# A change to a kernel

A Trainium2 kernel in raw Bass. Each change is traced through the code before it is run; then its result is given, and at the end why.

## The inputs

From the reference program:

~~~python
kernel_name = 'mk_metaformer_d2_conv_nchw1024_r4_f7f9a3'
~~~

The reference program's inputs, by name, type and shape:

~~~text
x: float32 [32, 256, 14, 14]
L0_conv_c1_centroids: float32 [64, 16, 4]
L0_conv_c1_lut: float32 [64, 16, 64]
L0_conv_c1_invt: float32 []
L0_conv_c2_centroids: float32 [64, 16, 9]
L0_conv_c2_lut: float32 [64, 16, 64]
L0_conv_c2_invt: float32 []
L0_conv_c3_centroids: float32 [16, 16, 4]
L0_conv_c3_lut: float32 [16, 16, 256]
L0_conv_c3_invt: float32 []
L0_conv_bn1_g: float32 [64]
L0_conv_bn1_b: float32 [64]
L0_conv_bn2_g: float32 [64]
L0_conv_bn2_b: float32 [64]
L0_conv_bn3_g: float32 [256]
L0_conv_bn3_b: float32 [256]
L0_ffn_router_w: float32 [32, 256]
L0_ffn_expert_weights: float32 [32, 256, 256]
L1_conv_W1: float32 [8, 16, 256]
L1_conv_b1: float32 [8, 16]
L1_conv_W2: float32 [8, 256, 16]
L1_conv_b2: float32 [8, 256]
L1_conv_Wg: float32 [8, 256]
L1_conv_bg: float32 [8]
L1_ffn_Wm: float32 [256, 256]
L1_ffn_bm: float32 [256]
L1_ffn_expert_emb: float32 [32, 16]
L1_ffn_W1: float32 [16, 32, 128]
L1_ffn_b1: float32 [16, 128]
L1_ffn_W2: float32 [16, 128, 32]
L1_ffn_b2: float32 [16, 32]
L1_ffn_Wo: float32 [256, 256]
L1_ffn_bo: float32 [256]
~~~

## The kernel

This version passes the check below. Parts that the changes do not touch are left out, as marked.

~~~python
from contextlib import ExitStack
import concourse.bass as bass
from concourse import mybir
F32 = mybir.dt.float32
F32R = mybir.dt.float32r
U32 = mybir.dt.uint32
ALU = mybir.AluOpType
ACT = mybir.ActivationFunctionType
AX = mybir.AxisListType
B, C, HH = 32, 256, 14
HW = HH * HH
IMGS = 2
# ... lines 13 to 15 left out
NSUB = CH // SUB
PADW = 16
PADHW = PADW * PADW
WID = 64
KC = 16
E0 = 32
NH, NE, HD, HID = 8, 16, 32, 128
NEG = -3.0e38
EPS_LN_C, EPS_LN_T = 1e-6, 1e-5
def wait(eng, sem, value):
    if not (isinstance(value, int) and value <= 0):
        eng.wait_ge(sem, value)
def staged(eng, front, back, count=T, slots=1, late=None):
# ... lines 29 to 46 left out
def build(nc, x, c1T, c2T, c3T, invts, lut1, lut2, lut3, bn1, bn2, bn3, routerT, w_moe,
          se_w1T, se_b1, se_w2T, se_b2, se_wgT, se_bg, wm, bm, emb, w1, b1, w2, b2, wo, bo, out):
    with ExitStack() as ctx:
        def sb(name, shape, dt=F32):
            return ctx.enter_context(nc.sbuf_tensor(name, shape, dt))
        def sem(name):
            return nc.alloc_semaphore(name=name)
# ... lines 54 to 61 left out
        V = sb("V", [128, 2, T, CH])
        BIG = sb("BIG", [128, E0 * 2 * C])
        OUT = BIG[:, 0:2 * T * CH].rearrange("p (h t c) -> p h t c", h=2, t=T)
        YS = sb("YS", [128, T, 2, IMGS])
        xv = sb("xv", [128, 2, 2, 2, CH])
        xs, vv = xv[:, 0], xv[:, 1]
        sq = sb("sq", [128, 2, CH])
        rs = sb("rs", [128, CH])
        ex = sb("ex", [128, 2, CH])
# ... lines 71 to 111 left out
        psN = ps_ctx.enter_context(nc.psum_tensor("psN", [128, 2, 512], F32))
# ... lines 113 to 120 left out
        xg_d = nc.dram_tensor("xg_d", [TILES * ROWS, C], F32)
        zeros = ex[:].rearrange("p h c -> p (h c)")[:, 0:ZF]
        s_zero, s_zf = sem("s_zero"), sem("s_zf")
        ypad_d = nc.dram_tensor("ypad_d", [WID, B * PADHW + 64], F32)
        x_v = x.rearrange("(t b) (h p) w -> t p h b w", b=IMGS, h=2)
        out_v = out.rearrange("(t b) (h p) w -> t p h b w", b=IMGS, h=2)
        s_const = sem("s_const")
        s_go = sem("s_go")
# ... lines 129 to 135 left out
        def dma_x(eng, t, n, u, free, need, landed):
            wait(eng, free, need)
            for h in range(2):
                src = x_v[t:t + 1] if isinstance(t, int) else x_v[bass.ds(t, 1)]
                eng.dma_start(xs[:, u, h].rearrange("p (b w) -> p b w", b=IMGS),
                              src[0, :, h]).then_inc(landed[u], 16)
        s_set = sem("s_set")
        s_iota = sem("s_iota")
        s_inv, s_cen = sem("s_inv"), [sem(f"s_cen{i}") for i in range(3)]
        s_lut = [sem(f"s_lut{i}") for i in range(3)]
# ... lines 146 to 228 left out
        def constants_dve_late(eng):
            eng.tensor_tensor(mask4c[:], mask4[:, 0:16], mask4[:, 16:32], ALU.add)
# ... lines 231 to 236 left out
            eng.tensor_scalar(lows[:], lows[:], -1.0, 1.0, ALU.mult, ALU.add)
            eng.tensor_scalar(in8[:, 0:1], in8[:, 1:2], -1.0, 1.0, ALU.mult, ALU.add).then_inc(s_set, 1)
# ... lines 239 to 245 left out
        class Centroids:
            def __init__(self, sb2, name, which, KP, blocks, per, groups, mask, bank):
# ... lines 248 to 258 left out
                self.small, self.w, self.cs, self.hi, self.ind = (sem(f"{name}_{x}") for x in ("small", "w", "cs", "hi", "ind"))
# ... lines 260 to 272 left out
            def sums(self, eng):
                eng.wait_ge(self.w, 1)
                for q in range(4):
                    if self.which == 0:
                        src = self.cb[:, :, 8 * q:8 * q + 8].rearrange("p b a k -> p b (a k)")
                    elif self.which == 1:
                        src = self.cb[:, q::4].rearrange("p b a k -> p b (a k)")
                    else:
                        src = self.cb[0:64, 0, q % 2 * 8:q % 2 * 8 + 8].rearrange("p a k -> p (a k)")
                    mm = eng.matmul(self.ps, row_pair[0:min(self.KP, 64) if self.which == 2 else self.KP, q], src,
                                    start=(q == 0), stop=(q == 3))
                mm.then_inc(self.cs, 1)
            def indices(self, eng):
                ps = self.ps.rearrange("p (g c) -> p g c", g=self.groups)
                eng.wait_ge(self.cs, 1)
                eng.tensor_copy(self.c_hi, ps).then_inc(self.hi, 1)
                eng.wait_ge(self.hi, 1)
                eng.tensor_tensor(self.c_lo, ps, self.c_hi.bitcast(F32), ALU.subtract).then_inc(self.hi, 1)
                eng.scalar_tensor_tensor(out=self.c_tm, in0=self.c_hi.bitcast(F32), scalar=row16[:, 0:1],
                                         in1=b_sel[:, 0:self.groups], op0=ALU.mult, op1=ALU.add).then_inc(self.hi, 1)
                eng.wait_ge(self.hi, 3)
                eng.scalar_tensor_tensor(out=self.ind_w[:], in0=self.c_lo, scalar=row17[:, 0:1],
                                         in1=self.c_tm, op0=ALU.mult, op1=ALU.add).then_inc(self.ind, 1)
        class Norm:
            def __init__(self, name, eps, bank=None):
                self.eps = eps
                self.bank = psM[:] if bank is None else bank
                self.mean, self.dev, self.sqr, self.var, self.log, self.rstd, self.done = (
                    sem(f"{name}_{x}") for x in ("mean", "dev", "sqr", "var", "log", "rstd", "done"))
            def pe_mean(self, eng, t, src):
                for h in range(2):
                    m = eng.matmul(self.bank[:, 0:CH], mean_w[:], src[:, h], start=(h == 0), stop=(h == 1))
                m.then_inc(self.mean, 1)
            def dve_dev(self, eng, t, src, dst):
                wait_alone(eng, self.mean, t + 1)
                eng.tensor_tensor(dst, src, self.bank[:, 0:CH].unsqueeze(1).to_broadcast([128, 2, CH]),
# ... lines 309 to 323 left out
            def dve_norm(self, eng, t, d, dst):
                wait_alone(eng, self.rstd, t + 1)
                return eng.tensor_tensor(dst, d, rs[:].unsqueeze(1).to_broadcast([128, 2, CH]), ALU.mult)
        def bn_coefs(name, halves, P, gb):
            s = sem(f"{name}_bn")
# ... lines 329 to 353 left out
        def amm8(name, first, KP, which, lut_s, blocks, mask, Y, SR):
            per = 64 // blocks
            with phase() as c2:
# ... lines 357 to 372 left out
                else:
# ... lines 374 to 377 left out
                    at8 = xv[:].rearrange("p a u h c -> p (a u h) c")
                S = {x: sem(f"{name}_{x}") for x in (
                    "wr", "one", "full", "frow", "xsum", "mean", "dev", "sqr", "sqs", "var", "ln", "rstd", "nrm", "vr", "nsc", "max",
                    "tr", "nmt", "sc", "exp", "z", "lz", "rec", "bc", "mul", "look", "lut", "out", "st")}
                ld = [sem(f"{name}_ld{u}") for u in range(3)]
                def live(c):
                    return 0 <= c < T
                with nc.Block() as block:
                    def tap_load(eng, t, taps):
                        for tap in taps:
                            off = (tap // 3) * PADW + tap % 3
                            src = ypad_d.ap()[:, off:off + B * PADHW].rearrange("(g c) (t r) -> t c g r", g=8, r=IMGS * PADHW)
                            eng.dma_start(pat[t % 3][tap:tap + 64:9].rearrange("p g b r -> p g (b r)")[:, :, 0:PADHW + HH * PADW],
                                          src[t][:, :, 0:PADHW + HH * PADW]).then_inc(ld[t % 3], 16)
# ... lines 392 to 417 left out
                    def _(eng):
# ... lines 419 to 429 left out
                        for s in range(T):
                            if first:
# ... lines 432 to 434 left out
                                eng.tensor_tensor(xh[:], xs[:, u, 0], xs[:, u, 1], ALU.add).then_inc(S["xsum"], 1)
# ... lines 436 to 439 left out
                                eng.tensor_tensor(qh[:], sq[:, 0], sq[:, 1], ALU.add).then_inc(S["sqs"], 1)
# ... lines 441 to 452 left out
                    def _(eng):
                        def scores(m, r):
# ... lines 455 to 463 left out
                            for i, j in enumerate(ROUNDS[r]):
                                if first:
                                    p = 32 * (j % 4)
                                    w_ = wb[p:p + 32, j // 4].rearrange("p a k -> p (a k)")[:, (j % 4) * 128:(j % 4) * 128 + 128]
                                    src = V[p:p + 32, j // 4, m]
                                else:
                                    w_ = wb[:, j].rearrange("p a k -> p (a k)")
                                    src = pat[m % 3][:, j].rearrange("p b (r w) -> p b r w", w=PADW)[:, :, 0:HH, 0:HH]
                                eng.matmul(ps4[:, i, 0:CH], w_, src, start=True, stop=False)
# ... lines 473 to 586 left out
                    def _(eng):
                        def negmax(f, sub):
                            if sub == 0:
                                wait(eng, S["tr"], f)
                            for bank in range(2):
                                wait(eng, S["nsc"], (f * NSUB + sub) * 2 + bank + 1)
                                if first:
                                    dst = nm[0:SR, sub, 64 * bank:64 * bank + 64].rearrange("p (q x) -> p q x", x=32)[:, :, 0:16]
                                    dst = dst.rearrange("p q (h c) -> p h q c", h=2)
                                    src = psN[0:SR, bank].rearrange("p (h q c k) -> p h q c k", h=2, q=2, k=KC)
                                else:
                                    dst = nm[0:SR, sub].rearrange("p (q x) -> p q x", x=32)[:, :, 8 * bank:8 * bank + 8]
                                    src = psN[0:SR, bank].rearrange("p (q c k) -> p q c k", q=4, k=KC)
                                eng.tensor_reduce(dst, src, AX.X, ALU.max, negate=True).then_inc(S["max"], 1)
# ... lines 601 to 647 left out
                    def _(eng):
# ... lines 649 to 657 left out
                        for s in range(T + 4):
# ... lines 659 to 682 left out
                            if live(f):
                                wait(eng, S["tr"], f + 1)
                                if first:
                                    src, dst = psN[:, 0, 0:CH], nmT[:]
                                else:
                                    src = psN[:, 0, 0:NSUB * SR].rearrange("p (r w) -> p r w", w=PADW)[:, :, 0:HH]
                                    dst = nmT[:].rearrange("p (r w) -> p r w", w=HH)
                                eng.activation(dst, src, ACT.Copy).then_inc(S["nmt"], 1)
# ... lines 691 to 693 left out
        def bn_pairs(name, gb):
            s = sem(f"{name}_bn")
            with nc.Block() as block:
# ... lines 697 to 701 left out
                def _(eng):
# ... lines 703 to 707 left out
                    eng.scalar_tensor_tensor(out=bnt[:, 1:2], in0=bnt[:, 0:1], scalar=bnt[:, 0:1], in1=aggr[:, 1, 1:2],
                                             op0=ALU.mult, op1=ALU.add).then_inc(s, 1)
# ... lines 710 to 727 left out
        s_pad0, s_pad, s_padst = sem("s_pad0"), sem("s_pad"), [sem(f"s_padst{q}") for q in range(PQ)]
# ... lines 729 to 731 left out
        def pad_store(eng, quarters):
            dst = ypad_d.ap()[:, 0:B * PADHW].rearrange("c (t b r) -> b c t r", b=IMGS, r=PADHW)
            for q in quarters:
                eng.wait_ge(s_pad, q + 1)
                ts = slice(CUTS[q], CUTS[q + 1])
                for b in range(IMGS):
                    eng.dma_start(dst[b][:, ts], ypad[64 * b:64 * b + 64, ts].rearrange("p t r w -> p t (r w)")).then_inc(s_padst[q], 16)
# ... lines 739 to 754 left out
        with phase() as c2:
# ... lines 756 to 768 left out
            S = {x: sem(f"c_{x}") for x in (
# ... lines 770 to 892 left out
                def _(eng):
                    for s in range(T + 4):
                        n, f, m, l = s, s - 1, s - 2, s - 3
                        if live(m):
                            wait(eng, S["sc"], m + 1)
                            wait(eng, S["mul"], m - 1)
                            eng.activation(exs[:, m % 2], ps4[:, :, 0:HALF], ACT.Exp).then_inc(S["exp"], 1)
                        if live(n):
                            wait(eng, S["sc"], n - 2)
                            wait(eng, S["yr"], n - 2)
                            eng.activation(y[:, n % 3], YB[:, n], ACT.Relu, bias=bnb[:, 0:1], scale=bns[:, 0:1]).then_inc(S["y"], 1)
                        if live(l - 1):
                            wait(eng, S["lut"], l)
                            eng.activation(OUT[:, :, l - 1], psMO[:, :, 0:CH], ACT.Copy).then_inc(S["out"], 1)
                        if live(f):
                            wait(eng, S["tr"], f + 1)
                            eng.activation(nmT[:], psN[:, 0, 0:CH], ACT.Copy).then_inc(S["nmt"], 1)
                        if live(m):
                            wait(eng, S["z"], m + 1)
                            eng.activation(rzb[:], psN[:, 1, 0:HALF], ACT.Ln).then_inc(S["lz"], 1)
                            wait(eng, S["lz"], m + 1)
                            eng.activation(rzb[:], rzb[:], ACT.Exp, scale=-1.0).then_inc(S["rec"], 1)
# ... lines 915 to 926 stand in the diff
        bo_s = sb("bo_s", [128, 2])
        foldm = sb("fold", [128, HD])
        rs16 = sb("rs16", [SUB, 6, NSUB * NH])
        rev16 = sb("rev16", [SUB, NE])
        rev_i = sb("rev_i", [SUB, NE], U32)
        wts = sb("wts", [128, CH])
        d_ctx = phase()
        def sbd(name, shape, dt=F32):
            return d_ctx.enter_context(nc.sbuf_tensor(name, shape, dt))
        w_moe_s = BIG
        SLOT = sbd("SLOT", [SUB, NT, 2], U32)
        P12 = sbd("P12", [SUB, NT, 2])
        EID = sbd("EID", [1, TILES], U32)
        GC = 2
        NGR = T // GC
        GS = GC * NSUB
        XB = 5
        r_ctx = ExitStack()
        def sbr(name, shape, dt=F32):
            return r_ctx.enter_context(nc.sbuf_tensor(name, shape, dt))
        router_s = sbr("router_s", [128, 2, E0])
        before = sbr("before", [SUB, SUB])
# ... lines 949 to 973 left out
        D = {k: sem(f"d_{k}") for k in ("w", "set", "const", "pre", "relu", "x1", "mean", "dev", "sqr", "var", "log", "rstd", "nrm",
                                        "tr", "lgd", "ev", "dl", "exp", "top", "e2", "mask", "tot", "rank", "rhsn", "nb", "rhsv", "rows",
                                        "rowv", "slot", "own", "eid", "chain", "wm")}
        d_ld = [sem(f"d_ld{u}") for u in range(2)]
        d_sc = [sem(f"d_sc{b}") for b in range(XB)]
        def freed_by(e):
            last = 0
            for h in range(2):
                lo, hi = max(512 * e, T * CH * h), min(512 * e + 512, T * CH * (h + 1))
                if lo < hi:
                    last = max(last, (hi - 1 - T * CH * h) // CH + 1)
            return last
        def of_chunk(t):
            return V[:, :, t]
        with nc.Block() as block:
# ... lines 989 to 1006 left out
            def _(eng):
                eng.memset(before[:], 1.0).then_inc(D["set"], 1)
# ... lines 1009 to 1012 left out
                eng.memset(owned[:], 0.0).then_inc(D["set"], 1)
                eng.wait_ge(D["set"], 2)
                eng.affine_select(out=before[:], in_=before[:], compare_op=ALU.is_ge, fill=0.0, base=-1,
                                  pattern=[[1, SUB]], channel_multiplier=-1).then_inc(D["set"], 1)
# ... lines 1017 to 1019 left out
                eng.wait_ge(D["set"], 3)
# ... lines 1021 to 1033 left out
            def _(eng):
# ... lines 1035 to 1041 left out
                def residual_in(t):
                    for h in range(2):
                        m = eng.scalar_tensor_tensor(out=pre[t % 2][:, h], in0=OUT[:, h, t], scalar=bns[:, h:h + 1],
                                                     in1=V[:, h, t], op0=ALU.mult, op1=ALU.add)
                    m.then_inc(D["pre"], 1)
                def residual(t):
                    wait(eng, d_ld[t % 2], (t // 2 + 1) * 32)
                    wait(eng, D["relu"], t + 1)
                    eng.tensor_tensor(of_chunk(t), xs[:, t % 2], pre[t % 2], ALU.add).then_inc(D["x1"], 1)
# ... lines 1051 to 1061 left out
                def best(g):
# ... lines 1063 to 1072 left out
                    step(eng.scalar_tensor_tensor(out=sc2[:], in0=MK[:, 0], scalar=NEG, in1=dl[:], op0=ALU.mult, op1=ALU.add))
                def second_best(g):
# ... lines 1075 to 1082 left out
                    eng.tensor_tensor(MS[:], MK[:, 0], MK[:, 1], ALU.add).then_inc(D["mask"], 1)
                def grow(g):
                    old, new = st[:, g % 2], st[:, (g + 1) % 2]
                    eng.tensor_tensor(vec[:, 0:1], old[:, 0:1], old[:, 2:3], ALU.add)
                    eng.scalar_tensor_tensor(out=vec[:, 1:2], in0=old[:, 1:2], scalar=float(ROWS), in1=old[:, 2:3],
                                             op0=ALU.mult, op1=ALU.add)
                    wait(eng, D["tot"], g + 1)
                    step(eng.tensor_tensor(new[:, 0:1], old[:, 0:1], tot_ps, ALU.add))
                    step(eng.tensor_scalar(col[:, 0:1], new[:, 0:1], 1.0 / ROWS, (ROWS - 1) / (2.0 * ROWS), ALU.mult, ALU.add))
                    step(eng.tensor_scalar(col[:, 1:2], col[:, 0:1], 8388608.0, None, ALU.add))
                    step(eng.tensor_scalar(new[:, 1:2], col[:, 1:2], -8388608.0, None, ALU.add))
                    step(eng.tensor_tensor(col[:, 2:3], new[:, 1:2], old[:, 1:2], ALU.subtract))
                    eng.tensor_scalar(rhs_n[:], before[0:E0, 0:E0], col[:, 2:3], old[:, 1:2], ALU.mult, ALU.add).then_inc(D["rhsn"], 1)
                def place(g):
# ... lines 1097 to 1103 left out
                    step(eng.tensor_tensor(col[:, 4:5], col[:, 3:4], col[:, 2:3], ALU.add))
                    step(eng.scalar_tensor_tensor(out=col[:, 6:7], in0=col[:, 2:3], scalar=1.0, in1=vec[:, 2:3],
                                                  op0=ALU.min, op1=ALU.mult))
                    step(eng.tensor_tensor(new[:, 2:3], old[:, 2:3], col[:, 6:7], ALU.add))
                def slots(g):
# ... lines 1109 to 1115 left out
                    step(eng.tensor_tensor(am[:], am[:], pos, ALU.add))
                    step(eng.tensor_tensor(MM[:], MK[:], am[:].unsqueeze(1).to_broadcast([SUB, 2, GS, E0]), ALU.mult))
                    step(eng.tensor_reduce(sl[:], MM[:], AX.X, ALU.add))
                    part = slice(g * GS, (g + 1) * GS)
                    eng.tensor_copy(SLOT[:, part].rearrange("p s j -> p j s"), sl[:]).then_inc(D["slot"], 1)
                def shares(g):
# ... lines 1122 to 1124 left out
                    step(eng.tensor_reduce(mx[:, 4], exa[:], AX.X, ALU.add))
                    step(eng.reciprocal(P12[:, part, 0], mx[:, 4]))
                    eng.tensor_tensor(P12[:, part, 1], mx[:, 5], P12[:, part, 0], ALU.mult)
                    step(eng.scalar_tensor_tensor(out=owned[:], in0=tiles_f[:], scalar=col[:, 3:4], in1=owned[:],
                                                  op0=ALU.is_lt, op1=ALU.add))
                    step(eng.scalar_tensor_tensor(out=owned[:], in0=tiles_f[:], scalar=col[:, 4:5], in1=owned[:],
                                                  op0=ALU.is_ge, op1=ALU.add))
# ... lines 1132 to 1155 left out
                eng.tensor_scalar(owned[:], owned[:], -1.0, float(NGR), ALU.mult, ALU.add).then_inc(D["own"], 1)
# ... lines 1157 to 1204 left out
            def _(eng):
# ... lines 1206 to 1217 left out
                def turn(f, half):
                    if half == 0:
# ... lines 1220 to 1223 left out
                    for k in (2 * half, 2 * half + 1):
# ... lines 1225 to 1234 left out
                    if half == 1:
# ... lines 1236 to 1278 left out
        X = {k: sem(f"x_{k}") for k in ("tr", "ev", "mm", "y")}
        x_ld = [sem(f"x_ld{u}") for u in range(2)]
        x_st = [sem(f"x_st{u}") for u in range(2)]
# ... lines 1282 to 1284 left out
        yr = [b[:].rearrange("p h c -> p (h c)")[:, 0:2 * C] for b in (ex, sq)]
# ... lines 1286 to 1348 left out
        UT = 256
        NTOK = B * HW
# ... lines 1351 to 1354 left out
        def early_tile(i):
            src = rz[:].rearrange("p h c -> p (h c)") if i < 0 else BIG[:, 2 * T * CH + 4 * CH:]
            at_ = max(i, 0) * 512
            return src[0:SUB, at_:at_ + 512].rearrange("p (s e) -> p s e", e=NE)
        early = {EQ: early_tile(-1), M2: early_tile(-1), M1: early_tile(0), L2: early_tile(1)}
        def route_tile(r, i):
            if r < EARLY:
                return early_tile(2 + r % 2) if i == EXP else early[i]
            return rt[:, i + r % 2 if i == EXP else i]
        GATE_STORES = []
        for r in range(T):
            cuts = [r * CH] + [c for c in range(0, NTOK, UT) if r * CH < c < (r + 1) * CH] + [(r + 1) * CH]
            GATE_STORES.append([(a // UT, a % UT, a - r * CH, b - a) for a, b in zip(cuts, cuts[1:])])
        def stored_gates(r):
            return 16 * sum(len(s) for s in GATE_STORES[:r])
        def gates_ps(use):
            return ps4[:, 3, 64:64 + CH] if use < EARLY else bank_pair(use)
        def route(eng, r, steps):
            L = lambda i: route_tile(r, i)
            S_ = lambda i: rs16[:, i]
            many = lambda i: rs16[:, i].unsqueeze(2).to_broadcast([SUB, NSUB * NH, NE])
            revb = rev16[:].unsqueeze(1).to_broadcast([SUB, NSUB * NH, NE])
            for i in steps:
                if i == 0:
                    wait(eng, q_ex[r % 2], (r // 2 + 1) * 16)
                wait(eng, Q["rt"], r * RT2 + i)
                if i == 0:
                    m = eng.tensor_reduce(S_(0), L(EXP), AX.X, ALU.max)
                if i == 1:
                    m = eng.tensor_reduce(S_(4), L(EXP), AX.X, ALU.add)
# ... lines 1385 to 1394 left out
                if i == 7:
                    m = eng.scalar_tensor_tensor(out=L(L2), in0=L(M1), scalar=NEG, in1=L(EXP), op0=ALU.mult, op1=ALU.add)
                if i == 8:
                    m = eng.tensor_reduce(S_(1), L(L2), AX.X, ALU.max)
                if i == 13:
                    m = eng.tensor_tensor(L(M2), L(M1), L(M2), ALU.add)
# ... lines 1401 to 1404 left out
                m.then_inc(Q["rt"], 1)
        def route_load(eng, r):
            wait(eng, Q["rt"], (r - 1) * RT2)
            eng.dma_start(route_tile(r, EXP).rearrange("p s e -> p (s e)"), ex_d.ap()[r]).then_inc(q_ex[r % 2], 16)
        def route_pe(eng, r, use):
            wait(eng, Q["rt"], (r + 1) * RT2)
            if r < EARLY:
                wait(eng, Q["got"], use)
            else:
                wait_room(eng, use)
            for s in range(NSUB):
                m = eng.transpose(gates_ps(use)[:, s * SUB:(s + 1) * SUB],
                                  route_tile(r, M1)[:, s * NH:(s + 1) * NH].rearrange("p h e -> p (h e)"), ident[0:SUB, 0:SUB])
            m.then_inc(Q["put"], 1)
        def route_copy(eng, r, use):
            wait(eng, Q["put"], use + 1)
            wait(eng, q_wst, stored_gates(r))
            eng.tensor_copy(wts[:], gates_ps(use)[:, 0:CH]).then_inc(Q["got"], 1)
        def route_store(eng, r, use):
            wait(eng, Q["got"], use + 1)
            for c, at_, off, n in GATE_STORES[r]:
                eng.dma_start(wt_d.ap()[c].rearrange("h e n -> (h e) n")[:, at_:at_ + n], wts[:, off:off + n]).then_inc(q_wst, 16)
        H = {k: sem(f"h_{k}") for k in ("w", "set", "scl", "w0", "y", "tr", "x2", "mean1", "dev1", "sq1", "var1", "log1", "rstd1", "n1",
                                        "ys", "gate", "max", "gexp", "hid", "div", "gtr", "gt", "bc", "mul", "w2", "sgx", "sig", "x3",
                                        "mean2", "dev2", "sq2", "var2", "log2", "rstd2", "n2", "lin", "hs", "hi", "lo", "lgd", "mx", "dl", "exp")}
        GB = 3
# ... lines 1431 to 1436 stand in the diff
        HE = NH * NE
        SE_E = 8
        SC = sbd("SC", [128, T, 2, IMGS])
        gath = sbd("gath", [SUB, GB, NSUB * 2, C])
        yn = sbd("yn", [SUB, 2, NSUB, C])
        w1t = sbd("w1t", [128, 2, 128])
        wgt = sbd("wgt", [128, 2, SE_E])
        w2t = sbd("w2t", [128, C])
        b1t = sbd("b1t", [128, 1])
        b2t = sbd("b2t", [SE_E, C])
        bgt = sbd("bgt", [1, SE_E])
        gate = sbd("gate", [IMGS, 2, SE_E])
        gs = sbd("gs", [IMGS, 3])
        gT = sbd("gT", [SE_E, IMGS])
        hid = sbd("hid", [128, IMGS])
        sg = sbd("sg", [128, 2, IMGS])
        wm_s = sbd("wm_s", [128, 2, C])
        bm_s = sbd("bm_s", [128, 2])
        embd = sbd("embd", [128, 4, NE])
        dlf = sbd("dlf", [SUB, NSUB * NH, NE])
        exf = sbd("exf", [SUB, 2, NSUB * NH, NE])
        mxf = sbd("mxf", [SUB, NSUB * NH])
        hs = BIG[:, 2 * T * CH:2 * T * CH + 4 * CH].rearrange("p (u h c) -> p u h c", u=2, h=2)
        hs_r = xs.bitcast(F32R)
        sq2, rs2 = ex, at[:, 0]
# ... lines 1462 to 1469 left out
        with nc.Block() as block:
            @block.sync
            def _(eng):
                for dst, src in ((w1t[:], se_w1T.rearrange("(h p) e -> p h e", p=128)), (wgt[:], se_wgT.rearrange("(h p) e -> p h e", p=128)),
                                 (w2t[:], se_w2T), (b1t[:], se_b1), (b2t[:], se_b2), (bgt[:], se_bg),
                                 (wm_s[:], wm.rearrange("(h p) e -> p h e", p=128)), (bm_s[:], bm)):
                    eng.dma_start(dst, src).then_inc(H["w"], 16)
                eng.wait_ge(H["set"], 1)
# ... lines 1478 to 1484 left out
                for c in range(T):
# ... lines 1486 to 1490 left out
                    if 2 <= c < 2 + EARLY:
                        eng.wait_ge(f_wst[c % 2], 16)
                        eng.wait_ge(Q["hi"], 3)
# ... lines 1494 to 1502 left out
            def _(eng):
                eng.memset(embd[:], 0.0).then_inc(H["set"], 1)
                eng.iota(rev_i[:], pattern=[[-1, NE]], base=NE, channel_multiplier=0).then_inc(Q["set"], 1)
                eng.wait_ge(Q["set"], 1)
                eng.tensor_copy(rev16[:], rev_i[:]).then_inc(Q["set"], 1)
                eng.memset(foldm[:], 0.0).then_inc(Q["set"], 1)
                for r in range(4):
                    eng.wait_ge(Q["set"], r + 3)
                    eng.affine_select(out=foldm[:], in_=foldm[:], compare_op=ALU.not_equal, fill=1.0,
                                      base=-32 * r, pattern=[[-1, HD]], channel_multiplier=1).then_inc(Q["set"], 1)
# ... lines 1513 to 1519 left out
                def split(c):
                    wait(eng, H["hs"], c + 1)
                    wait(eng, f_hst, c * 32)
                    eng.tensor_copy(hs_r[:, 0], hs[:, c % 2]).then_inc(H["hi"], 1)
                    wait(eng, H["hi"], c + 1)
# ... lines 1525 to 1532 left out
            def _(eng):
                def weigh_second(c):
                    wait(eng, h_g[c % GB], (c // GB + 1) * 16 * NSUB * 2)
                    wait(eng, H["w0"], c + 1)
                    for s in range(NSUB):
                        m = eng.scalar_tensor_tensor(out=yn[:, c % 2, s], in0=gath[:, c % GB, 2 * s + 1],
                                                     scalar=P12[:, c * NSUB + s, 1:2], in1=yn[:, c % 2, s],
                                                     op0=ALU.mult, op1=ALU.add)
                        if s % 2 == 1:
                            m.then_inc(H["y"], 1)
                def add_experts(c):
                    wait(eng, H["tr"], c + 1)
                    eng.tensor_tensor(V[:, :, c], V[:, :, c], psN[:, :, 0:CH], ALU.add).then_inc(H["x2"], 1)
# ... lines 1546 to 1548 left out
                def normalise_1(c):
# ... lines 1550 to 1552 left out
                    eng.tensor_reduce(YS[:, c], OUT[:, :, c].rearrange("p h (b w) -> p h b w", b=IMGS), AX.X, ALU.add).then_inc(H["ys"], 1)
# ... lines 1554 to 1565 left out
                def excite(c):
                    wait(eng, H["sgx"], c + 1)
                    eng.tensor_scalar(sg[:], sg[:], 1.0, None, ALU.add).then_inc(H["sig"], 1)
# ... lines 1569 to 1571 left out
                    for h in range(2):
                        for b in range(IMGS):
                            w_ = slice(b * HW, (b + 1) * HW)
                            m = eng.scalar_tensor_tensor(out=V[:, h, c, w_], in0=OUT[:, h, c, w_], scalar=SC[:, c, h, b:b + 1],
                                                         in1=V[:, h, c, w_], op0=ALU.mult, op1=ALU.add)
# ... lines 1577 to 1584 left out
                def choose(c):
# ... lines 1586 to 1590 left out
                    eng.tensor_tensor(dlf[:], lgs, mxf[:].unsqueeze(2).to_broadcast([SUB, NSUB * NH, NE]),
# ... lines 1592 to 1595 left out
                for s in range(1, T + 8):
# ... lines 1597 to 1618 left out
                    if s == 3:
                        eng.wait_ge(Q["w"], 7 * 16)
                        eng.tensor_copy(w1_r[:], w1_s[:]).then_inc(Q["hi"], 1)
                    if s in (4, 5):
                        eng.wait_ge(Q["hi"], 1)
                        rows = slice(32 if s == 4 else 96, 64 if s == 4 else 128)
                        eng.tensor_tensor(w1_r[rows], w1_s[rows], w1_r[rows].bitcast(F32), ALU.subtract).then_inc(Q["hi"], 1)
                        eng.wait_ge(Q["set"], 2)
# ... lines 1627 to 1632 left out
            def _(eng):
# ... lines 1634 to 1659 left out
                def heads(c):
# ... lines 1661 to 1663 left out
                    for m_ in range(2):
                        m = eng.activation(hs[:, c % 2, m_], ps4[:, m_, 0:CH], ACT.Identity, bias=bm_s[:, m_:m_ + 1])
# ... lines 1666 to 1673 left out
                def sigmoid_exp(c):
                    wait(eng, H["w2"], c + 1)
# ... lines 1676 to 1682 left out
                for s in range(1, T + 8):
# ... lines 1684 to 1687 left out
                    if live(s - 6):
                        heads(s - 6)
# ... lines 1690 to 1704 left out
            def _(eng):
# ... lines 1706 to 1752 left out
                def gate_out(c):
                    wait(eng, H["mul"], c + 1)
                    for h in range(2):
                        dst = sg_ps[:, h * IMGS:(h + 1) * IMGS]
                        eng.matmul(dst, w2t[:, h * 128:(h + 1) * 128], hid[:], start=True, stop=False)
                        m = eng.matmul(dst, b2t[:, h * 128:(h + 1) * 128], gT[:], start=False, stop=True)
                    m.then_inc(H["w2"], 1)
                def linear(c):
                    wait(eng, H["n2"], c + 1)
                    wait(eng, H["hs"], c)
                    for m_ in range(2):
                        for h in range(2):
                            m = eng.matmul(ps4[:, m_, 0:CH], wm_s[:, h, m_ * 128:(m_ + 1) * 128], vv[:, c % 2, h],
                                           start=(h == 0), stop=(h == 1))
                    m.then_inc(H["lin"], 1)
                def logits(c):
                    wait(eng, H["hs"], c + 1)
                    wait(eng, H["dl"], c)
                    for s in range(NSUB):
                        for m_ in range(2):
                            dst = psL[:, s * HE + m_ * 64:s * HE + m_ * 64 + 64]
                            m = eng.matmul(dst, hs[:, c % 2, m_, s * SUB:(s + 1) * SUB],
# ... lines 1775 to 1794 left out
                        variance_2(s - 5)
                    if live(s - 3):
                        gate_turn(s - 3)
                    if live(s - 6):
                        logits(s - 6)
                    if live(s - 3):
                        gate_spread(s - 3)
                    if live(s - 4):
                        mean_2(s - 4)
                    if s in EARLY_STEPS:
                        r, steps = EARLY_STEPS[s]
                        if steps[-1] == RT2 - 1:
                            route_pe(eng, r, r)
        d_ctx.close()
        BLK = 512
        UNITS = [(UT * (w // 2), UT, 4 * (w % 2), 4) for w in range(2 * (NTOK // UT))]
        UNITS.append((NTOK // UT * UT, NTOK % UT, 0, NH))
        NU = len(UNITS)
        NG = 4 * NU
        NB = 2
        PARTS = [(c * UT, min(UT, NTOK - c * UT)) for c in range(-(-NTOK // UT))]
        hid = BIG[:, 0:16 * BLK].rearrange("p (m c) -> p m c", m=8)
        gacc = BIG[:, 16 * BLK:20 * BLK].rearrange("p (a c) -> p a c", a=2)
# ... lines 1818 to 1824 stand in the diff
        ps_ctx.close()
# ... lines 1826 to 1833 stand in the diff
        PACE = 11
        over = 4 * NU
        for r in reversed(range(EARLY, T)):
            over = min(over, NEEDED[r] - 6)
            while over + 2 in FOLD or over + 2 in LAST:
                over -= 1
            ROUTE[over + 2] = r
            over -= PACE
            LOADS.setdefault(max(0, over - 2), []).append(r)
            clear = list(range(over, over + PACE))
# ... lines 1844 to 1849 stand in the diff
            TAKEN.append((reader, count))
            return len(TAKEN) - 1
        for k in range(SLOTS):
            EXTRAS[k] = [kind for kind, table in (("last", LAST), ("route", ROUTE), ("fold", FOLD)) if k in table]
            for e in range(4):
                if k < NG:
                    FIRST_PAIR[4 * k + e] = take("gel", 4 * k + e + 1)
                for kind in EXTRAS[k] if e == 0 else ():
                    EXTRA_USE[kind, k] = uses
                    guest = k - 2 < NG
                    PAIR_OF[uses] = PAIR_OF[BLOCK_USE[k - 2, 0]] if guest else take("got", uses + 1)
                    if guest:
                        GUEST_OF[uses] = BLOCK_USE[k - 2, 0]
                        TAKEN[PAIR_OF[uses]] = ("got", uses + 1)
                    uses += 1
            if 0 < k <= NG:
                pair = take("got", uses + NB)
                for b in range(NB):
                    BLOCK_USE[k - 1, b] = uses
                    PAIR_OF[uses] = pair
                    uses += 1
        def bank_pair(use):
            return psA[PAIR_OF[use] % PAIRS_PS]
        def wait_pair(eng, pair):
            if pair >= PAIRS_PS:
                reader, count = TAKEN[pair - PAIRS_PS]
                wait(eng, Q[reader], count)
        def wait_room(eng, use):
            if use in GUEST_OF:
                wait(eng, Q["got"], GUEST_OF[use] + 1)
            else:
                wait_pair(eng, PAIR_OF[use])
        def done_group(g):
            return BLOCK_USE[g, NB - 1] + 1 if g >= 0 else 0
        STORES = []
        for tok, n in PARTS:
            cuts = [tok] + [c for c in range(0, NTOK, HW) if tok < c < tok + n] + [tok + n]
            STORES.append([(a // HW, a % HW, a - tok, b - a) for a, b in zip(cuts, cuts[1:])])
        def stored(c):
            return 16 * sum(len(s) for s in STORES[:c])
# ... lines 1890 to 1895 stand in the diff
            for r in range(4):
                eng.dma_start(x_r[32 * r:32 * r + 32, w % 2, 0:heads * n].bitcast(F32).rearrange("p (q c) -> p q c", q=heads),
                              hs_d.ap()[r // 2, 32 * head:32 * (head + heads), tok:tok + n].rearrange(
                                  "(q p) c -> p q c", q=heads)).then_inc(q_stk[w % 2], 16)
        def gates_load(eng, g):
            wait(eng, Q["got"], done_group(g - 3))
            tok, n, head, heads = UNITS[g // 4]
            for e in range(4):
                src = wt_d.ap()[tok // UT, head:head + heads, g % 4 * 4 + e, 0:n]
                eng.dma_start(wb[32 * e:32 * e + 32, g % 3].rearrange("p (q c) -> p q c", q=heads),
                              src.partition_broadcast(32)).then_inc(q_wb[g % 3], 16)
        with nc.Block() as block:
            @block.sync
            def _(eng):
                heads_load(eng, 0)
                eng.dma_start(w2_s[:], w2).then_inc(Q["w2"], 16)
                gates_load(eng, 0)
                gates_load(eng, 1)
                eng.dma_start(wo_s[:], wo.rearrange("(h p) e -> p h e", p=128)).then_inc(Q["wo"], 16)
                for k in range(SLOTS):
                    if k % 4 == 0 and k // 4 + 1 < NU:
                        heads_load(eng, k // 4 + 1)
                    for r in LOADS.get(k, ()):
                        route_load(eng, r)
                    if k in ROUTE:
                        route_store(eng, ROUTE[k], EXTRA_USE["route", k])
# ... lines 1922 to 1927 stand in the diff
                        for image, at_, off, n in STORES[c]:
                            eng.dma_start(out[image, m_ * 128:(m_ + 1) * 128, at_:at_ + n],
                                          fin[:, m_, off:off + n]).then_inc(q_st[m_], 16)
                for m_ in range(2):
# ... lines 1932 to 1943 stand in the diff
                    w = m // 16
                    if m % 16 == 0:
                        wait(eng, q_stk[w % 2], (w // 2 + 1) * 64)
                    wait_pair(eng, FIRST_PAIR[m])
                    for b in range(NB):
                        mm = eng.matmul(psA[FIRST_PAIR[m] % PAIRS_PS][:, b * BLK:(b + 1) * BLK], w1_r[:, m % 16],
                                        x_r[:, w % 2, b * BLK:(b + 1) * BLK], start=True, stop=True)
                    mm.then_inc(Q["mm1"], 1)
                def second(g, b):
                    use = BLOCK_USE[g, b]
                    wait(eng, Q["gel"], 4 * g + 4)
                    if b == 0:
                        wait_room(eng, use)
                    for e in range(4):
                        mm = eng.matmul(bank_pair(use)[32 * e:32 * e + 32, b * BLK:(b + 1) * BLK], w2_s[:, g % 4 * 4 + e],
                                        hid[:, (4 * g + e) % 8, b * BLK:(b + 1) * BLK], start=True, stop=True,
                                        tile_position=(0, 32 * e))
                    mm.then_inc(Q["put"], 1)
                def fold(w, use):
                    tok, n, head, heads = UNITS[w]
                    wait(eng, Q["acc"], 3 * w + 3)
                    wait_room(eng, use)
                    for q in range(heads):
                        mm = eng.matmul(bank_pair(use)[q % 4 * 32:q % 4 * 32 + 32, q // 4 * n:(q // 4 + 1) * n], foldm[:],
                                        gacc[:, w % 2, q * n:(q + 1) * n], start=True, stop=True,
                                        tile_position=(0, q % 4 * 32))
# ... lines 1970 to 1979 stand in the diff
                    if k == 1:
                        eng.wait_ge(Q["w2"], 16)
                    if k == min(LAST):
                        eng.wait_ge(Q["wo"], 16)
                    for e in range(4):
                        if k < NG:
                            first(4 * k + e)
                        if e == 0 and "fold" in EXTRAS[k]:
                            fold(FOLD[k], EXTRA_USE["fold", k])
                        if e == 0 and "last" in EXTRAS[k]:
                            last(*LAST[k], EXTRA_USE["last", k])
                        if e == 0 and "route" in EXTRAS[k]:
                            route_pe(eng, ROUTE[k], EXTRA_USE["route", k])
                    for b in range(NB if 0 < k <= NG else 0):
                        second(k - 1, b)
            @block.scalar
            def _(eng):
                eng.preload_act_table_set("gelu_and_others")
                for m in range(4 * NG):
                    if m % 4 == 0:
                        wait(eng, Q["put"], done_group(m // 4 - 2))
                    wait(eng, Q["mm1"], m + 1)
                    eng.activation(hid[:, m % 8], psA[FIRST_PAIR[m] % PAIRS_PS][:], ACT.Gelu,
                                   bias=b1_s[:, m % 16:m % 16 + 1]).then_inc(Q["gel"], 1)
            @block.vector
            def _(eng):
                def weigh(g, b):
                    use = BLOCK_USE[g, b]
                    w = g // 4
                    if b == 0:
                        wait(eng, q_wb[g % 3], (g // 3 + 1) * 64)
# ... lines 2011 to 2017 stand in the diff
                        if b == 0:
                            wait(eng, Q["acc"], a - 1)
                    wait(eng, Q["put"], use + 1)
                    eng.scalar_tensor_tensor(out=dst, in0=bank_pair(use)[:, b * BLK:(b + 1) * BLK], scalar=b2_s[:, g % 4:g % 4 + 1],
                                             in1=wb[:, g % 3, b * BLK:(b + 1) * BLK], op0=ALU.add,
                                             op1=ALU.mult).then_inc(Q["got"], 1)
# ... lines 2024 to 2030 stand in the diff
                    n = PARTS[c][1]
                    wait(eng, Q["put"], use + 1)
                    wait(eng, q_st[m_], stored(c))
                    eng.scalar_tensor_tensor(out=fin[:, m_, 0:n], in0=bank_pair(use)[:, 0:n], scalar=bo_s[:, m_:m_ + 1],
                                             in1=tokens(c)[:, m_], op0=ALU.add, op1=ALU.add).then_inc(Q["got"], 1)
                for k in range(SLOTS):
                    if "last" in EXTRAS[k]:
                        finish(*LAST[k], EXTRA_USE["last", k])
                    if "route" in EXTRAS[k]:
                        route_copy(eng, ROUTE[k], EXTRA_USE["route", k])
                    if "fold" in EXTRAS[k]:
                        combine(FOLD[k], EXTRA_USE["fold", k])
                    for r, i in STEPS.get(k, ()):
                        route(eng, r, (i,))
                    for b in range(NB if 0 < k <= NG else 0):
                        weigh(k - 1, b)
def arrays(i):
    import numpy as np
    a = {k: np.asarray(v) for k, v in i.items()}
    ac = np.ascontiguousarray
    r = {}
    r["x"] = a["x"].reshape(B, C, HW)
# ... lines 2053 to 2074 left out
    r["w2"] = ac(a["L1_ffn_W2"].transpose(1, 0, 2))
    r["b2"] = ac(a["L1_ffn_b2"].reshape(4, 4 * HD).T)
    r["wo"] = a["L1_ffn_Wo"]
    r["bo"] = ac(a["L1_ffn_bo"].reshape(2, 128).T)
    return r
def kernel(**inputs):
# ... lines 2081 to 2086 left out
    args = [nc.dram_tensor(k, v.shape, _mybir.dt.from_np(v.dtype), kind="ExternalInput").ap() for k, v in ins.items()]
    args.append(nc.dram_tensor("out", (B, C, HW), _mybir.dt.float32, kind="ExternalOutput").ap())
# ... lines 2089 to 2091 left out
~~~

## The check

Each version is built for the chip and then run in the instruction-level simulator with its race detector on. The run must end, and the outputs must be finite and agree with the reference within bounds. A version can fail by a data race, a semaphore race, a deadlock, NaN or inf, wrong values, a read of memory that it has not written, or a refusal by the build. The simulator fills memory that was never written with NaN and refuses most reads of bytes that still belong to an earlier tile.

## Change 1, to the kernel above

~~~diff
--- before.py
+++ after.py
@@ -915,12 +915,14 @@
         bn_coefs("c", 2, 128, gb3)
         NT = T * NSUB
         yg_d = nc.dram_tensor("yg_d", [TILES * ROWS, C], F32)
-        Q = {k: sem(f"q_{k}") for k in ("w", "w2", "wo", "set", "hi", "mm1", "gel", "put", "got", "acc", "rt")}
+        Q = {k: sem(f"q_{k}") for k in ("w", "w2", "wo", "set", "hi", "mm1", "gel", "put", "got", "acc", "half", "comb", "rt")}
         q_wst = sem("q_wst")
         q_ex = [sem(f"q_ex{a}") for a in range(2)]
         q_stk = [sem(f"q_stk{a}") for a in range(2)]
         q_wb = [sem(f"q_wb{a}") for a in range(3)]
         q_st = [sem(f"q_st{a}") for a in range(2)]
+        q_part = [sem(f"q_part{a}") for a in range(2)]
+        q_fold = [sem(f"q_fold{a}") for a in range(2)]
         w1_r = sb("w1_r", [128, NE, HID], F32R)
         b1_s = sb("b1_s", [HID, NE])
         b2_s = sb("b2_s", [128, 4])
@@ -1431,6 +1433,7 @@
         h_g = [sem(f"h_g{b}") for b in range(GB)]
         f_hst = sem("f_hst")
         f_wst = [sem(f"f_wst{u}") for u in range(2)]
+        part_d = nc.dram_tensor("part_d", [2, 128, 4, 256], F32)
         hs_d = nc.dram_tensor("hs_d", [2, C, T * CH], F32)
         wt_d = nc.dram_tensor("wt_d", [-(-(T * CH) // 256), NH, NE, 256], F32)
         ex_d = nc.dram_tensor("ex_d", [T, SUB, NSUB * NH * NE], F32)
@@ -1818,7 +1821,9 @@
         gsum = BIG[:, 20 * BLK:24 * BLK].rearrange("p (a c) -> p a c", a=2)
         wb = BIG[:, 24 * BLK:30 * BLK].rearrange("p (a c) -> p a c", a=3)
         fin = BIG[:, 30 * BLK:30 * BLK + 2 * UT].rearrange("p (a c) -> p a c", a=2)
-        comb = ex[:].rearrange("p h c -> p (h c)")[:, 0:2 * UT].rearrange("p (a c) -> p a c", a=2)
+        spare = xv[:].rearrange("p a u h c -> p (a u h c)")
+        comb = spare[:, 0:4 * UT].rearrange("p (i a c) -> p i a c", i=2, a=2)
+        fold4 = spare[:, 4 * UT:12 * UT].rearrange("p (i e c) -> p i e c", i=2, e=4)
         w2_s = sb("w2_s", [HID, NE, HD])
         wo_s = sb("wo_s", [128, 2, C])
         x_r = sb("x_r", [128, 2, NB * BLK], F32R)
@@ -1826,8 +1831,9 @@
         PAIRS_PS = 4
         psA = [ctx.enter_context(nc.psum_tensor(f"psA{a}", [128, NB * BLK], F32)) for a in range(PAIRS_PS)]
         rt = sb("rt", [SUB, 6, NSUB * NH, NE])
-        FOLD = {4 * w + 6: w for w in range(NU)}
-        LAST = {8 * c + 11 + m_: (c, m_) for c in range(len(PARTS) - 1) for m_ in range(2)}
+        MOVED = NU - 3
+        FOLD = {4 * w + 6: w for w in range(MOVED, NU)}
+        LAST = {8 * c + (15 + 2 * m_ if 2 * c < MOVED else 11 + m_): (c, m_) for c in range(len(PARTS) - 1) for m_ in range(2)}
         LAST.update({4 * NU + 3 + m_: (len(PARTS) - 1, m_) for m_ in range(2)})
         NEEDED = [8 * ((CH * r) // UT) for r in range(T)]
         ROUTE, STEPS, LOADS = {}, {}, {}
@@ -1844,6 +1850,7 @@
             for i in range(RT2):
                 STEPS.setdefault(clear[i * len(clear) // RT2], []).append((r, i))
         SLOTS = 4 * NU + 5
+        LAST_SLOT = {c: k for k, (c, m_) in LAST.items() if m_ == 1}
         EXTRAS, EXTRA_USE, BLOCK_USE, uses = {}, {}, {}, EARLY
         FIRST_PAIR, PAIR_OF, GUEST_OF, TAKEN = {}, {}, {}, []
         def take(reader, count):
@@ -1890,6 +1897,17 @@
         def tokens(c):
             tok, n = PARTS[c]
             return V[:].rearrange("p h t c -> p h (t c)")[:, :, tok:tok + n]
+        def sums_of(w):
+            return w // 2 + 1
+        def part_store(eng, w):
+            wait(eng, Q["acc"], 3 * w + 3)
+            wait(eng, Q["comb"], w - 1)
+            eng.dma_start(part_d.ap()[w % 2].rearrange("p q c -> p (q c)"), gacc[:, w % 2]).then_inc(q_part[w % 2], 16)
+        def part_load(eng, w):
+            wait(eng, q_part[w % 2], 16 * sums_of(w))
+            src = part_d.ap()[w % 2].rearrange("(e r) q c -> q r e c", e=4)
+            for q in range(4):
+                eng.dma_start(fold4[32 * q:32 * q + 32, w % 2], src[q]).then_inc(q_fold[w % 2], 16)
         def heads_load(eng, w):
             wait(eng, Q["mm1"], 16 * (w - 1))
             tok, n, head, heads = UNITS[w]
@@ -1922,6 +1940,10 @@
                     if k + 2 < NG:
                         wait(eng, q_wst, stored_gates(sum(need <= k + 2 for need in NEEDED)))
                         gates_load(eng, k + 2)
+                    if k % 4 == 1 and 0 <= k // 4 - 1 < MOVED:
+                        part_store(eng, k // 4 - 1)
+                    if k % 4 == 2 and 0 <= k // 4 - 1 < MOVED:
+                        part_load(eng, k // 4 - 1)
                     if k in LAST:
                         c, m_ = LAST[k]
                         wait(eng, Q["got"], EXTRA_USE["last", k] + 1)
@@ -1932,12 +1954,22 @@
                     eng.wait_ge(q_st[m_], stored(len(PARTS)))
             @block.gpsimd
             def _(eng):
+                def sum_parts(w):
+                    f = fold4[:, w % 2]
+                    wait(eng, q_fold[w % 2], 64 * sums_of(w))
+                    eng.tensor_tensor(f[:, 0:2], f[:, 0:2], f[:, 2:4], ALU.add).then_inc(Q["half"], 1)
+                    wait(eng, Q["half"], w + 1)
+                    if w >= 4:
+                        wait(eng, Q["put"], EXTRA_USE["last", LAST_SLOT[w // 2 - 2]] + 1)
+                    eng.tensor_tensor(comb[:, w // 2 % 2, w % 2], f[:, 0], f[:, 1], ALU.add).then_inc(Q["comb"], 1)
                 for w in range(NU):
                     for g in range(1, 4):
                         a = 3 * w + g - 1
                         wait(eng, Q["got"], done_group(4 * w + g))
                         wait(eng, Q["acc"], a)
                         eng.tensor_tensor(gacc[:, w % 2], gacc[:, w % 2], gsum[:, a % 2], ALU.add).then_inc(Q["acc"], 1)
+                        if g == 2 and 0 < w <= MOVED:
+                            sum_parts(w - 1)
             @block.tensor
             def _(eng):
                 def first(m):
@@ -1970,10 +2002,13 @@
                     mm.then_inc(Q["put"], 1)
                 def last(c, m_, use):
                     n = PARTS[c][1]
-                    wait(eng, Q["got"], EXTRA_USE["fold", 4 * min(2 * c + 1, NU - 1) + 6] + 1)
+                    if 2 * c < MOVED:
+                        wait(eng, Q["comb"], 2 * c + 2)
+                    else:
+                        wait(eng, Q["got"], EXTRA_USE["fold", 4 * min(2 * c + 1, NU - 1) + 6] + 1)
                     wait_room(eng, use)
                     for h in range(2):
-                        mm = eng.matmul(bank_pair(use)[:, 0:n], wo_s[:, h, m_ * 128:(m_ + 1) * 128], comb[:, h, 0:n],
+                        mm = eng.matmul(bank_pair(use)[:, 0:n], wo_s[:, h, m_ * 128:(m_ + 1) * 128], comb[:, c % 2, h, 0:n],
                                         start=(h == 0), stop=(h == 1))
                     mm.then_inc(Q["put"], 1)
                 for k in range(SLOTS):
@@ -2011,7 +2046,10 @@
                     if g % 4 == 0:
                         dst = gacc[:, w % 2, b * BLK:(b + 1) * BLK]
                         if b == 0 and w > 1:
-                            wait(eng, Q["put"], EXTRA_USE["fold", 4 * w - 2] + 1)
+                            if w - 2 < MOVED:
+                                wait(eng, q_part[w % 2], 16 * sums_of(w - 2))
+                            else:
+                                wait(eng, Q["put"], EXTRA_USE["fold", 4 * w - 2] + 1)
                     else:
                         a = 3 * w + g % 4 - 1
                         dst = gsum[:, a % 2, b * BLK:(b + 1) * BLK]
@@ -2024,7 +2062,8 @@
                 def combine(w, use):
                     tok, n, head, heads = UNITS[w]
                     wait(eng, Q["put"], use + 1)
-                    dst = comb[:, 0:2, 0:n] if heads == NH else comb[:, w % 2, 0:n]
+                    wait(eng, Q["put"], EXTRA_USE["last", LAST_SLOT[w // 2 - 2]] + 1)
+                    dst = comb[:, w // 2 % 2, 0:2, 0:n] if heads == NH else comb[:, w // 2 % 2, w % 2, 0:n]
                     src = bank_pair(use)[:, 0:2 * n].rearrange("p (a c) -> p a c", a=2) if heads == NH else bank_pair(use)[:, 0:n]
                     eng.tensor_copy(dst, src).then_inc(Q["got"], 1)
                 def finish(c, m_, use):
~~~

### Trace

1. Hunks in order.
   - Q gains `half` and `comb`. `q_part` and `q_fold` are new, two each, so six semaphores are added.
   - DRAM `part_d` [2,128,4,256] is new.
   - `comb` moves from `ex` into `xv`, double-buffered by c%2. `fold4` also lies in `xv`.
   - FOLD keeps only w ≥ MOVED, and LAST is shifted. `LAST_SLOT` is new.
   - `sums_of`, `part_store` and `part_load` are new, and sync calls the last two.
   - gpsimd gets `sum_parts`.
   - PE `last` waits on `comb` and indexes c%2.
   - Vector `weigh` waits on `q_part`.
   - `combine` gets one extra `put` wait and new indices.

2. Constants. CH = 392, T = 16, NTOK = 6272, UT = 256. UNITS has 48 + 1 entries, so NU = 49, NG = 196 and MOVED = 46. FOLD is {190:46, 194:47, 198:48}. LAST for c = 0..22 is 8c+15 and 8c+17 (last pair 191, 193). For c = 23 it is 195, 196, and for c = 24 it is 199, 200. SLOTS = 201, and no key collides.

3. Space in `xv`. It has 2·2·2·392 = 3136 floats per partition. `comb` takes 0:1024 and `fold4` takes 1024:3072, which fits without overlap. The printed users of `xs`, `vv` and `hs_r` come before the last block. The printed lines of the last block read neither; they use `x_r`, `rt`, `BIG` and `V`. The only SBUF growth would be from new tensors, and there are none.

4. Is the moved sum the same arithmetic? `foldm` is [128,32], with ones at p − 32r = j. So fold gives out[32q+r, c] = Σ_e gacc[32e+r, q·256+c]. `part_load` views rows as `(e r)` and puts [r, e, c] at partitions 32q..32q+31. `sum_parts` adds e 0,1 to e 2,3, then the two halves. The result goes to `comb[:, w // 2 % 2, w % 2]`, and `last` reads `comb[:, c % 2, h]` with c = w//2 and h = w%2. This agrees. The shapes match: `gacc[:, w % 2]` holds 1024 = 4·256, all written since every moved unit has 4 heads and n = 256. Unit 48 (8 heads, n = 128) still folds, into `comb[:, 0, 0:2, 0:128]`, where c = 24 reads.

5. gacc reuse. Does unit w overwrite gacc while the store of w−2 reads? Vector waits `q_part[w%2]` ≥ 16·((w−2)//2+1). For w = 2 that is 16, for w = 3 it is 16, and for w = 47 it is 16·23, the count after store 45. Store w itself waits for acc 3w+3, which vector's own writes precede, so it cannot meet the wait early. For w = 48, w−2 = 46 is not moved and the wait names fold slot 4·48−2 = 190, a present key.

6. part_d and fold4 reuse. `part_store(w)` waits `comb` ≥ w−1, so sum_parts(w−2) has finished, and that one had waited for all four loads of w−2. The following `part_load(w)` stands behind it on sync, so fold4[w%2] is free. Store-to-load waits q_part ≥ 16·(w//2+1). The Trainium skill's DMA page says the same queue does not order two DMAs and that the completion semaphore does; that is the wait used. `q_fold` gets four DMAs of 16 and the reader waits for 64·(w//2+1), the full total. The next load on that parity comes only after the `comb` wait, so no partial counts mix.

7. Pool pair. The first add writes f[:,0:2] and the second reads it. Both stay on their own partitions, and `wait(eng, Q["half"], w + 1)` stands between. All operands are SBUF fp32, legal for gpsimd.

8. comb reuse. sum_parts(4) and sum_parts(5) write index 0, which c = 0 read. They wait `put` of LAST_SLOT[0] = 17, the m_ = 1 matmul, with m_ = 0 earlier on PE. At w = 45, LAST_SLOT[20] = 177. In combine, w = 46 and 47 use LAST_SLOT[21] = 185, and w = 48 uses LAST_SLOT[22] = 193. The earlier gpsimd writes are ordered too, since those `last` matmuls waited comb ≥ 44 and 46.

9. `last` read side. c = 0 waits comb ≥ 2, both halves. c = 22 waits comb ≥ 46, and 46 calls exist (unit w = 1..46, g = 2). c = 23 waits `got` of fold slot 194 and c = 24 that of 198; both keys exist.

10. Deadlock? sum_parts(w−1) runs in unit w after group 4w+2. It needs part_load(w−1) at sync slot 4w+2, whose preceding gates_load(4w+4) needs only group 4w+1. While gpsimd is held there, vector can pass group 4w+3 (acc ≥ 3w+1 is reached). Group 4w+4 needs store(w−1) at slot 4w+1. PE at slot 8c+15 needs sum_parts(2c+1), hence group 8c+10 and sync slot 8c+10, both earlier. Last trip: sum_parts(45) follows group 186, with its load at slot 186, and PE reads at slot 191. Sync part_store(w) at 4w+5 needs acc 3w+3, which follows sum_parts(w−1) and its load at 4w+2. No cycle.

11. Route placement changes with FOLD and LAST. For r = 15, over = 170 gives slot 172, then over = 159. For r = 14, slot 161 is LAST (8·18+17), so it moves to 160. For r = 13 it is 148, r = 12 136, r = 3 28, r = 2 16. For r = 14 down to 2, every route slot is one after the first step slot of r+1, and `route_copy` runs before the steps in that slot. Steps 0 and 1 printed only reduce EXP. The old table, recomputed for r = 14, gives 157 against 156, the same gap. Stores land by NEEDED − 4 (172 for 176), and gates_load waits at NEEDED − 2. Whether later unseen steps wait is left out, but the spacing is unchanged.

12. PSUM pairs. A guest `last` at k ≤ 197 uses the bank of block (k−2, 0) after its `got`; 256 columns fit in that first bank. Only one extra per slot exists, so put and got orders agree on PE and vector. Slots 198 to 200 take fresh pairs.

13. Semaphore total. The printed H set counts 49 with its lists, D 40, X 8, Q and its lists 21, and each of possibly two amm8 calls 32. With centroids, norms and the third mixer, the sum grows further, and six are added. Whether phases release semaphores is left out, so this stays an open risk of a build refusal and not a finding.

14. Weighing. The riskiest new access is the overwrite of gacc and comb by later units. It is closed by vector's `wait(eng, q_part[w % 2], 16 * sums_of(w - 2))` and gpsimd's `put` wait on LAST_SLOT. Nothing printed fails, so a pass is forecast, with the semaphore count as the remaining doubt.

Verdict before the run: it passes the check (chance of passing: 82 in 100).

### Result

The version passed the check. It also gave the right result on a Trainium2 chip.

## Why change 1 passed

A near version failed with a data race:

~~~text
PsumBankConflict: PSUM bank conflict (core 0): DVE READ(psA0) and the earlier PE WRITE(psA0) both use PSUM bank 0, partitions 0-31, and nothing orders them: the earlier instruction is PE instruction #8064 and engine DVE is only synchronized with PE instructions through #8063.
Prior Instruction I-20290 :  PE Matmult wait:S[q_got]>=437 out=[dt.float32@psA0_set:[[1024, 128], [1, 256]]] in=[dt.float32@xv_set:[[3136, 128], [1, 256]], dt.float32@wo_s_set:[[512, 128], [1, 128]]] start_tensor_calc=True stop_tensor_calc=False tile_size=(128, 128) tile_position=(0, 0) 
[cut]
~~~

From that version to this one:

~~~diff
--- before.py
+++ after.py
@@ -1834,5 +1834,5 @@
         MOVED = NU - 3
         FOLD = {4 * w + 6: w for w in range(MOVED, NU)}
-        LAST = {8 * c + (14 + 2 * m_ if 2 * c < MOVED else 11 + m_): (c, m_) for c in range(len(PARTS) - 1) for m_ in range(2)}
+        LAST = {8 * c + (15 + 2 * m_ if 2 * c < MOVED else 11 + m_): (c, m_) for c in range(len(PARTS) - 1) for m_ in range(2)}
         LAST.update({4 * NU + 3 + m_: (len(PARTS) - 1, m_) for m_ in range(2)})
         NEEDED = [8 * ((CH * r) // UT) for r in range(T)]
~~~

The version holds because no slot carries two extras. `FOLD` has keys 190, 194 and 198. The last moved pair in `LAST` has keys 191 and 193, from `15 + 2 * m_`.

The near version used `14 + 2 * m_`, which puts (22, 0) at 190, where `FOLD` already has unit 46. `EXTRAS` numbers the uses in the order last, route, fold, but the tensor queue issues `fold` before `last`. `finish` waits for `put` at the use of `last` plus one. The `put` of `fold` meets that wait before the `last` matmuls have finished.

The message fits: DVE is synchronized through PE #8063, and #8064 is a `last` matmul (`xv_set`, `wo_s_set`, start without stop). Its `q_got` >= 437 also matches. Before the uses of block 188 come 2·188 blocks, 44 `last` uses and 16 route uses, which makes 436. The guest wait is one more.

DVE is likely in `finish`, since the message does not name the reading instruction. Both guests also shared one bank, so `last` would overwrite the fold result before `combine` read it (not run).

The rule comes from the code: a counted `put` names a matmul only if uses are numbered in issue order. The skill's PSUM page makes such an overlap a hardware collision.

The trace in hindsight. The forecast was right. Step 2 decided it: it listed the keys 190, 194, 198 against 191, 193 and found no collision. Step 12 drew the consequence, that `put` and `got` orders agree with one extra per slot. Step 14 named the reuse of `gacc` and `comb` as the riskiest place. Those waits do hold, but the near version broke at the slot keys.



The route slots 172, 160, 148, 136, 28 and 16 in step 11 recount correctly, as do the semaphore counts 49, 40, 8, 21 and 32 in step 13. Steps 3, 11 and 13 rested partly on left-out lines. The result settles the semaphore budget of step 13 and the route spacing of step 11 for this version.

To carry over. When a change moves entries in a slot table whose users share one counted semaphore, list the keys of every table up to the last trip. Where two fall in one slot, compare the order that numbers the uses with the order in which the producing engine issues them.
